# Windowed attention with global tokens and expert mixture, then a second layer

A Trainium2 kernel in raw Bass, and a series of changes to it. Each change is traced through the code, then its result is given.

The first layer runs eight pairs of heads and experts: seven trips of a hardware loop, then a last body with `more` False that has no next pair to prepare. In each of those seven trips PE writes 24 units, listed in `UNITS`, in turn into the two halves of the PSUM tensor `stage`, and ACT or DVE reads each one out. `stage_full` counts the written units, `stage_read_act` and `stage_read_dve` count the reads, and `stage_free` makes PE wait until the unit two places earlier has been read. Operands are split into a high part by ACT and a low part by DVE or Pool, and `three` multiplies them in three matmuls. Because the waits compare with fixed counts of 24, 18 or 6 per pair, units that are absent in the prologue or the last pair must be made up by extra increments.

## The inputs

The reference program's inputs, by name, type and shape:

~~~text
L0_attn_hidden_states: float32 [1, 1024, 256]
L0_attn_Wq: float32 [256, 2048]
L0_attn_Wk: float32 [256, 2048]
L0_attn_Wv: float32 [256, 2048]
L0_attn_Wo: float32 [2048, 256]
L0_ffn_router_weight: float32 [16, 256]
L0_ffn_router_bias: float32 [16]
L0_ffn_gate_up_proj: float32 [16, 256, 512]
L0_ffn_gate_up_proj_bias: float32 [16, 512]
L0_ffn_down_proj: float32 [16, 256, 256]
L0_ffn_down_proj_bias: float32 [16, 256]
L1_attn_Wk: float32 [256, 256]
L1_attn_Wv: float32 [256, 256]
L1_attn_Wr: float32 [256, 256]
L1_attn_time_decay: float32 [256]
L1_ffn_gate_w: float32 [16, 256]
L1_ffn_w_gate: float32 [16, 256, 176]
L1_ffn_w_up: float32 [16, 256, 176]
L1_ffn_w_down: float32 [16, 176, 256]
L1_ffn_sw_gate: float32 [256, 352]
L1_ffn_sw_up: float32 [256, 352]
L1_ffn_sw_down: float32 [352, 256]
~~~

## The kernel

This version passes the check below. Parts that the changes do not touch are left out, as marked.

~~~python
from contextlib import ExitStack
import concourse.bass as bass
from concourse import mybir
F32 = mybir.dt.float32
F32R = mybir.dt.float32r
BF16 = mybir.dt.bfloat16
U32 = mybir.dt.uint32
ALU = mybir.AluOpType
ACT = mybir.ActivationFunctionType
AX_X = mybir.AxisListType.X
P = 128
T, H = 1024, 256
NT, KC = T // P, H // P
HEADS, HD = 16, 128
PAIRS = HEADS // 2
WINDOW, GLOBALS = 64, 16
HALF = WINDOW // 2
SCALE = HD ** -0.5
WIN = P + WINDOW
KW = WIN + GLOBALS
VT = NT + 1
TP = VT * P
KB = WIN - P + GLOBALS
EXPERTS, FD, TOPK = 16, 256, 4
ALPHA, LIMIT = 1.702, 7.0
EPS = 1e-5
OUTSIDE = 1e30
UNITS = (["sg0", "gate00", "up00", "gate10", "up10", "q1", "k1", "down00", "down10",
          "sg1", "gate01", "up01", "gate11", "up11", "q0", "k0", "v0", "v1", "v2", "v3", "down01", "down11",
          "wo0", "wo1"])
NEXT = 6
LATE = 4
NU = len(UNITS)
BY_ACT = [u for u in UNITS if u[:2] in ("sg", "up")]
BY_DVE = [u for u in UNITS if u not in BY_ACT]
NA, ND = len(BY_ACT), len(BY_DVE)
V_TILES = [(0, 3), (3, 5), (5, 7), (7, 9)]
NS = 2 * NT
NP = NS + 1
GR = HALF + GLOBALS
NW = 10
ID = 176
IC = ID // 2
SD = 352
S_CHUNKS = [(0, 128), (128, 256), (256, 352)]
CAP = 128
GW = H + EXPERTS
NONE = 999.0
RING = ([(u, "dve") for u in ("wkT", "wvT", "wrT", "gwT", "xT00", "xT01", "xT10", "xT11", "logits")] +
# ... lines 50 to 54 left out
RNAMES = [u for u, _ in RING]
def after(i, per, n):
    return i * per + (per + n)
def full(i, u):
    return after(i, NU, UNITS.index(u) + 1)
def read_dve(i, u):
    return after(i, ND, BY_DVE.index(u) + 1)
def read_act(i, u):
    return after(i, NA, BY_ACT.index(u) + 1)
def ring_reads(u, reader):
    return sum(r == reader for _, r in RING[:RNAMES.index(u) + 1])
def build(nc, x, wq, wk, wv, wo, rw, rb, gup, gub, dnp, dnb, l1, out):
    with ExitStack() as ctx:
        def sb(name, shape, dt=F32, c=ctx):
            return c.enter_context(nc.sbuf_tensor(name, shape, dt))
        def sem(name):
            return ctx.enter_context(nc.semaphore(name))
# ... lines 72 to 169 left out
        pm = [ctx.enter_context(nc.psum_tensor("stage", [P, 2, T], F32)),
              ctx.enter_context(nc.psum_tensor("ps_s", [P, 512], F32)),
              ctx.enter_context(nc.psum_tensor("ps_t", [P, 512], F32)),
              ctx.enter_context(nc.psum_tensor("ps_o", [P, T], F32))]
# ... lines 174 to 177 left out
        def ring_of(u):
            return ring[RNAMES.index(u) % 4]
# ... lines 180 to 293 left out
        def stage_of(u):
            return stage[:, UNITS.index(u) % 2, :]
        def expert_pieces(b):
            gr_ = gu_raw[:].rearrange("p k (d s) -> p k s d", s=2)
            return [(guw[0][:, b, k], guw[1][:, b, k], gr_[:, k]) for k in range(KC)] + \
                   [(dnw[0][:, b], dnw[1][:, b], dn_raw[:])]
# ... lines 300 to 302 left out
        def _(sp):
# ... lines 304 to 308 left out
            with sp.Fori(0, PAIRS) as i:
                sp.wait_ge(stage_read_dve, read_dve(i - 1, "v3"))
                for n in range(2):
                    sp.dma_start(vb[n][0:WIN - P, :, :].bitcast(F32), vp[n][0:WIN - P, 1:VT, :].bitcast(F32))\
                        .then_inc(vb_ready, 16)
                    sp.dma_start(vb[n][WIN - P:KB, :, :].bitcast(F32),
                                 vp[n][HALF:HALF + GLOBALS, 0:1, :].bitcast(F32).broadcast_to([GLOBALS, NT, 2 * HD]))\
                        .then_inc(vb_ready, 16)
            sp.wait_ge(stage_read_dve, read_dve(PAIRS - 1, "wo1"))
            for n, w in enumerate((l1["Wk"], l1["Wv"], l1["Wr"])):
                sp.dma_start(kvr_raw[:, n, :, :], w.rearrange("(c p) d -> p c d", p=P)).then_inc(l1_loaded, 16)
# ... lines 320 to 327 left out
            def load(e, b):
                for n, w in enumerate((l1["w_gate"], l1["w_up"])):
                    sp.dma_start(eg_raw[:, b, :, n, :], w[e].rearrange("(k p) n -> p k n", p=P)).then_inc(ew_loaded[b], 16)
                sp.dma_start(ed_raw[:, b, :, :], l1["w_down"][e].rearrange("(c p) n -> p c n", p=IC)).then_inc(ew_loaded[b], 16)
# ... lines 332 to 341 left out
        def _(pool):
            seq = 0
            def step(ins):
                nonlocal seq
                ins.then_inc(pool_seq, 1)
                seq += 1
                pool.wait_ge(pool_seq, seq)
# ... lines 349 to 371 left out
            def load_expert(e):
                pool.dma_start(gu_raw[:], gup[e].rearrange("(k p) n -> p k n", p=P)).then_inc(ex_loaded, 16)
                pool.dma_start(dn_raw[:], dnp[e].rearrange("(c p) n -> p c n", p=P)).then_inc(ex_loaded, 16)
            def load_qkv(g):
                for n, w in enumerate((wq, wk, wv)):
                    pool.dma_start(qkv_raw[:, n, :, :], w.rearrange("(k p) (g n) -> g p k n", p=P, n=2 * HD)[g])\
                        .then_inc(qkv_loaded, 16)
            def load_wo(g):
                pool.dma_start(wo_raw[:], wo.rearrange("(g j d) n -> g d j n", j=2, d=HD)[g]).then_inc(wo_loaded, 16)
            def lows(i, n0, pieces):
                for n, piece in enumerate(pieces):
                    pool.wait_ge(w_hi, after(i, NW, n0 + n + 1))
                    nc.gpsimd.tensor_tensor(piece[1], piece[2], piece[0].bitcast(F32), ALU.subtract).then_inc(w_lo, 1)
                pool.wait_ge(w_lo, after(i, NW, n0 + len(pieces)))
# ... lines 386 to 408 left out
            weights(PAIRS - 1, 0)
            pool.wait_ge(stage_read_dve, read_dve(PAIRS - 1, "wo1"))
            step(nc.gpsimd.memset(before[:], 1.0))
            step(nc.gpsimd.affine_select(out=before[:], in_=before[:], compare_op=ALU.is_gt, fill=0.0,
# ... lines 413 to 422 left out
            def weights_lo(i, b):
                pool.wait_ge(ew_hi, after(i, 2, b + 1))
                nc.gpsimd.tensor_tensor(egw[1][:, b], eg_raw[:, b], egw[0][:, b].bitcast(F32), ALU.subtract)
                nc.gpsimd.tensor_tensor(edw[1][:, b], ed_raw[:, b], edw[0][:, b].bitcast(F32), ALU.subtract)\
                    .then_inc(ew_lo, 1)
# ... lines 428 to 431 left out
        def _(act):
# ... lines 433 to 443 left out
            def split_hi(i, n, piece):
                nc.scalar.activation(piece[0], piece[2], ACT.Copy).then_inc(w_hi, 1)
            def even_expert(i, n):
                if n == 0:
                    act.wait_ge(ex_loaded, i * 64 + 96)
                    act.wait_ge(stage_full, full(i, "down10"))
                split_hi(i, n, expert_pieces(0)[n])
            def next_qkv(i, n):
                if n == 0:
                    act.wait_ge(qkv_loaded, i * 48 + 96)
                    act.wait_ge(stage_full, full(i, "k1"))
                split_hi(i, n, qkv_pieces[n])
            def q_hi(i, j):
                act.wait_ge(stage_full, full(i, f"q{j}"))
                act.wait_ge(scores_full, after(i, NS, NT * (2 - j)))
                nc.scalar.activation(qT[0][:, HALF:HALF + T], stage_of(f"q{j}"), ACT.Copy, scale=-SCALE)\
                    .then_inc(qkv_hi, 1)
            def k_hi(i, j):
                act.wait_ge(stage_full, full(i, f"k{j}"))
                for dst, src in k_windows(kw[0], stage_of(f"k{j}")):
                    ins = nc.scalar.activation(dst, src, ACT.Copy)
                ins.then_inc(qkv_hi, 1)
            def v_hi(i, v):
                a, b = V_TILES[v]
                act.wait_ge(stage_full, full(i, f"v{v}"))
                if v == 0:
                    act.wait_ge(pv_done, after(i, NP, NP))
# ... lines 471 to 483 left out
            def body(i, more):
                def up_bias(c, j):
                    return ebias[:, 1, c, bass.ds(i * 2 + j, 1)]
                def exps(j, s):
                    n = NT * j + s
                    act.wait_ge(smax_done, after(i, NS, n + 1))
                    act.wait_ge(pt_full, after(i, NP, n - 1))
                    nc.scalar.activation(pr[:, n % 2, 0:KW], sm[:, n % 2, :], ACT.Exp, bias=nm[:, n % 2:n % 2 + 1],
                                         scale=-1.0, accum_out=rs[:, n % 2:n % 2 + 1]).then_inc(exp_done, 1)
                def global_exps(j):
                    rows = slice(HALF * j, HALF * j + GLOBALS)
                    act.wait_ge(gmin_done, after(i, 2, j + 1))
                    act.wait_ge(pt_full, after(i, NP, 0))
                    nc.scalar.activation(pg[rows, HALF:HALF + T], stage_of(f"sg{j}")[rows, :], ACT.Exp,
                                         bias=gm[rows, 0:1], scale=-1.0, accum_out=gs[rows, 0:1])\
                        .then_inc(stage_read_act, 1)
                def tanh(j, c):
                    act.wait_ge(stage_read_dve, read_dve(i, f"gate{c}{j}"))
                    act.wait_ge(h_ready, after(i, 4, 2 * j + c))
                    nc.scalar.activation(ff[:, 1], ff[:, 0], ACT.Tanh, scale=ALPHA / 2).then_inc(tanh_done, 1)
                def up(j, c):
                    act.wait_ge(stage_full, full(i, f"up{c}{j}"))
                    act.wait_ge(h_lo, after(i, 4, 2 * j + c))
                    nc.scalar.activation(ff[:, 2], stage_of(f"up{c}{j}"), ACT.Identity,
                                         bias=up_bias(c, j), scale=0.5).then_inc(stage_read_act, 1)
                def hidden_hi(j, c):
                    act.wait_ge(h_ready, after(i, 4, 2 * j + c + 1))
                    if c == 0:
                        act.wait_ge(stage_full, full(i - 1, "down11") if j == 0 else full(i, "down10"))
                    nc.scalar.activation(hh[0][:, c], ff[:, 2], ACT.Copy).then_inc(h_hi, 1)
                def probs_hi(n):
                    act.wait_ge(pt_full, after(i, NP, n + 1))
                    act.wait_ge(pv_done, after(i, NP, n - 1))
                    nc.scalar.activation(pT[0][:, n % 2, :], ps_t[:, 0:2 * P], ACT.Copy).then_inc(pt_hi, 1)
                def head(j):
                    for s in range(NT):
                        exps(j, s)
                        if s == 0:
                            global_exps(j)
                        for c in range(2):
                            if s == 3 + 4 * c:
                                tanh(j, c)
                            if s == 4 + 4 * c:
                                up(j, c)
                            if s == 6 + 4 * c:
                                hidden_hi(j, c)
                        if s:
                            probs_hi(NT * j + s - 1)
                        if j == 0:
                            if s < 3:
                                if s == 0:
                                    act.wait_ge(ex_loaded, i * 64 + 64)
                                    act.wait_ge(stage_full, full(i - 1, "down11"))
                                split_hi(i, s, expert_pieces(1)[s])
                            if s == 5:
                                act.wait_ge(wo_loaded, i * 16 + 16)
                                act.wait_ge(stage_full, after(i, NU, 0))
                                split_hi(i, 3, wo_piece)
                        elif more:
                            if s < 3:
                                next_qkv(i, s)
                            elif s in (4, 5, 6):
                                even_expert(i, s - 4)
                    up(j, 1)
                    probs_hi(NT * j + NT - 1)
                    hidden_hi(j, 1)
                    if j == 0 or more:
                        q_hi(i, 1 - j)
                        k_hi(i, 1 - j)
                    if j == 1:
                        act.wait_ge(pt_full, after(i, NP, NP))
                        nc.scalar.activation(pgT[:, :, 0, :], ps_t[:, 0:VT * GR].rearrange("p (t g) -> p t g", t=VT),
                                             ACT.Copy).then_inc(pt_hi, 1)
                    act.wait_ge(pv_done, after(i, NP, NT * (j + 1)))
                    if j == 0:
                        act.wait_ge(stage_full, after(i, NU, 0))
                    nc.scalar.activation(oT[0][:, j, GLOBALS:T], ps_o[:, GLOBALS:T], ACT.Copy).then_inc(out_hi, 1)
                def global_outputs():
                    act.wait_ge(pv_done, after(i, NP, NP))
                    nc.scalar.activation(og[:], ps_s[0:2 * GR, 0:2 * HD], ACT.Copy).then_inc(og_copied, 1)
                    if more:
                        v_hi(i, 0)
                        v_hi(i, 1)
# ... lines 567 to 581 left out
            def ring_hi_of(u, dst, src):
                act.wait_ge(ring_full, RNAMES.index(u) + 1)
                nc.scalar.activation(dst, src, ACT.Copy).then_inc(ring_hi, 1)
# ... lines 585 to 615 left out
            def expert_hi(i, b):
                act.wait_ge(ew_loaded[b], i * 48 + 48)
                act.wait_ge(f2_full, after(i, 2, b - 1))
                nc.scalar.activation(egw[0][:, b], eg_raw[:, b], ACT.Copy)
                nc.scalar.activation(edw[0][:, b], ed_raw[:, b], ACT.Copy).then_inc(ew_hi, 1)
# ... lines 621 to 673 left out
        def _(pe):
            for s_, per in ((stage_full, NU - NEXT - LATE), (scores_full, NS), (pt_full, NP), (pv_done, NP)):
                pe.sem_inc(s_, per)
            def three(out_, a, b, start, stop):
                nc.tensor.matmul(out_, a[0], b[0], start=start, stop=False, skip_group_check=True)
                nc.tensor.matmul(out_, a[0], b[1], start=False, stop=False, skip_group_check=True)
                return nc.tensor.matmul(out_, a[1], b[0], start=False, stop=stop, skip_group_check=True)
# ... lines 681 to 696 left out
                                              ident[0:EXPERTS, 0:EXPERTS])
            ins.then_inc(small_T, 1)
            pe.wait_ge(xT_lo, KC)
            pe.wait_ge(rwT_ready, 1)
            for t in range(NT):
                for k in range(KC):
                    a = [xT[n][:, k, HALF + t * P:HALF + (t + 1) * P] for n in range(2)]
                    ins = three(ps_t[:, t * EXPERTS:(t + 1) * EXPERTS], a, [rwT[n][:, k, :] for n in range(2)],
                                k == 0, k == KC - 1)
            ins.then_inc(logits_full, 1)
            def stage_free(i, u):
                n = UNITS.index(u) - 2
                last, i_ = UNITS[n], (i if n >= 0 else i - 1)
                pe.wait_ge(*((stage_read_act, read_act(i_, last)) if last in BY_ACT
                             else (stage_read_dve, read_dve(i_, last))))
            def project(i, u, parts, n_half=(0, 1), absent=0):
                o = stage_of(u)
                if 0 in n_half:
                    stage_free(i, u)
                for h in n_half:
                    for k in range(KC):
                        b = [xT[n][:, k, HALF + h * 512:HALF + (h + 1) * 512] for n in range(2)]
                        ins = three(o[:, h * 512:(h + 1) * 512], parts(k), b, k == 0, k == KC - 1)
                if 1 in n_half:
                    ins.then_inc(stage_full, 1 + absent)
            def project_qk(i, n, j):
                project(i, f"{'qk'[n]}{j}", lambda k: [qkvw[m][:, n, k, j * HD:(j + 1) * HD] for m in range(2)])
            def project_v(i, v):
                a, b = V_TILES[v]
                u = f"v{v}"
                stage_free(i, u)
                for t in range(a, b):
                    o = stage_of(u)[:, (t - a) * 2 * HD:(t - a + 1) * 2 * HD]
                    for k in range(KC):
                        ins = three(o, [xT[n][:, k, t * P:(t + 1) * P] for n in range(2)],
                                    [qkvw[n][:, 2, k, :] for n in range(2)], k == 0, k == KC - 1)
                ins.then_inc(stage_full, 3 if v == 3 and isinstance(i, int) else 1)
            pe.wait_ge(w_lo, after(-1, NW, 7))
            for n in range(2):
                project_qk(-1, n, 0)
            for v in range(4):
                project_v(-1, v)
            pe.wait_ge(scores_ready, 1)
            for t in range(NT):
                ins = nc.tensor.transpose(ps_o[0:EXPERTS, t * P:(t + 1) * P], scores[:, :, t], ident[:])
            ins.then_inc(scT_full, 1)
            pe.wait_ge(scT_ready, 1)
            pe.wait_ge(stage_read_dve, read_dve(-1, "v3"))
            for t in range(NT):
                ins = nc.tensor.matmul(stage[:, t // 4, (t % 4) * H:(t % 4 + 1) * H], scT[:, t * P:(t + 1) * P],
                                       dnb_sb[:], start=True, stop=True)
                if t % 4 == 3:
                    ins.then_inc(stage_full, 1)
            def body(i, more):
                def scores_of(j, s):
                    n = NT * j + s
                    pe.wait_ge(smax_done, after(i, NS, n))
                    three(ps_s[:, 0:KW], [qT[m][:, HALF + s * P:HALF + (s + 1) * P] for m in range(2)],
                          [kw[m][:, s, :] for m in range(2)], True, True).then_inc(scores_full, 1)
                def global_scores(j):
                    u = f"sg{j}"
                    stage_free(i, u)
                    for h in range(2):
                        ins = three(stage_of(u)[:, h * 512:(h + 1) * 512],
                                    [qT[n][:, HALF * (1 - j):HALF * (1 - j) + P] for n in range(2)],
                                    [kw[n][:, 4 * h:4 * h + 4, HALF:HALF + P] for n in range(2)], True, True)
                    ins.then_inc(stage_full, 1)
                def expert_piece(j, s):
                    u = ("gate0", "up0", "gate1", "up1")[s // 2]
                    g, c = (0 if u[0] == "g" else 1), int(u[-1])
                    if s == 0:
                        pe.wait_ge(w_lo, after(i, NW, 0 if j == 0 else 3))
                    project(i, f"{u}{j}", lambda k: [guw[n][:, j, k, g, c * P:(c + 1) * P] for n in range(2)],
                            (s % 2,), NEXT if j == 1 and s == NT - 1 and not more else 0)
                def down(j):
                    pe.wait_ge(h_lo, after(i, 4, 2 * j + 2))
                    for q in range(2):
                        u = f"down{q}{j}"
                        stage_free(i, u)
                        for t in range(4):
                            tt = 4 * q + t
                            for c in range(2):
                                ins = three(stage_of(u)[:, t * H:(t + 1) * H],
                                            [hh[n][:, c, tt * P:(tt + 1) * P] for n in range(2)],
                                            [dnw[n][:, j, c, :] for n in range(2)], c == 0, c == 1)
                        ins.then_inc(stage_full, 1)
                def transposed(n):
                    pe.wait_ge(p_norm, after(i, NS, n + 1))
                    pe.wait_ge(pt_lo, after(i, NP, n))
# ... lines 786 to 802 left out
                def head(j):
                    pe.wait_ge(stage_read_dve, read_dve(i, "k1") if j else read_dve(i - 1, "k0"))
                    for s in range(NT):
                        scores_of(j, s)
                        if s == 0:
                            global_scores(j)
                        expert_piece(j, s)
                        if s >= 1:
                            transposed(NT * j + s - 1)
                        if s >= 2:
                            weighted_values(j, s - 2)
                    if j == 1 and more:
                        pe.wait_ge(w_lo, after(i, NW, 7))
                    if j == 0 or more:
                        project_qk(i, 0, 1 - j)
                    transposed(NT * j + NT - 1)
                    weighted_values(j, NT - 2)
                    if j == 0 or more:
                        project_qk(i, 1, 1 - j)
                    if j == 1:
                        pe.wait_ge(pt_lo, after(i, NP, NS))
                        pe.wait_ge(pg_ready, after(i, 2, 2))
                        pe.sem_inc(held, 1)
                        for t in range(VT):
                            ins = nc.tensor.transpose(ps_t[:, t * GR:(t + 1) * GR], pg[:, t * P:(t + 1) * P],
                                                      ident[0:GR, 0:GR])
                        ins.then_inc(pt_full, 1)
                    weighted_values(j, NT - 1)
                def global_values():
                    pe.wait_ge(pt_lo, after(i, NP, NP))
                    for t in range(VT):
                        for n in range(2):
                            ins = nc.tensor.matmul(ps_s[0:2 * GR, 0:2 * HD],
                                                   pgT[:, t].rearrange("p n g -> p (n g)"), vp[n][:, t, :],
                                                   start=t == 0 and n == 0, stop=t == VT - 1 and n == 1,
                                                   skip_group_check=True)
                    ins.then_inc(pv_done, 1)
# ... lines 840 to 842 left out
                        ins = nc.tensor.matmul(ps_t[:, j * GLOBALS:(j + 1) * GLOBALS], og[:, j * HD:(j + 1) * HD],
                                               og_sum[:, j, :], start=True, stop=True)
                    ins.then_inc(gcols_full, 1)
                head(0)
                down(0)
                head(1)
                if more:
                    project_v(i, 0)
                global_values()
                if more:
                    project_v(i, 1)
                global_columns()
                if more:
                    project_v(i, 2)
                    project_v(i, 3)
                down(1)
                pe.wait_ge(w_lo, after(i, NW, 4))
                pe.wait_ge(out_lo, after(i, 3, 3))
                for q in range(2):
                    u = f"wo{q}"
                    stage_free(i, u)
                    for t in range(4):
                        tt = 4 * q + t
                        for j in range(2):
                            ins = three(stage_of(u)[:, t * H:(t + 1) * H],
                                        [oT[n][:, j, tt * P:(tt + 1) * P] for n in range(2)],
                                        [wow[n][:, j, :] for n in range(2)], j == 0, j == 1)
                    ins.then_inc(stage_full, 1)
            with pe.Fori(0, PAIRS - 1) as i:
                body(i, True)
            body(PAIRS - 1, False)
            for s_, per in ((g_full, 2), (xt_full, 2), (sb_full, 4), (f1_full, 2), (mt_full, 2), (f2_full, 2),
                            (sc_done, 2)):
                pe.sem_inc(s_, per)
            def ring_free(u):
                n = RNAMES.index(u) - 4
                if n >= 0:
                    last, reader = RING[n]
                    pe.wait_ge(ring_act if reader == "act" else ring_dve, ring_reads(last, reader))
            pe.wait_ge(stage_read_dve, read_dve(PAIRS - 1, "wo1"))
            pe.wait_ge(l1_loaded, 9 * 16)
            for n, u in enumerate(("wkT", "wvT", "wrT")):
# ... lines 885 to 909 left out
            ins.then_inc(ring_full, 1)
            def ring_project(u, w, parts, shift, h):
                ring_free(u)
                for k in range(KC):
                    b = [x2T[n][:, k, shift + h * 512:shift + (h + 1) * 512] for n in range(2)]
                    ins = three(ring_of(u)[0:w, :], parts(k), b, k == 0, k == KC - 1)
                ins.then_inc(ring_full, 1)
# ... lines 917 to 932 left out
            def shared(c, h):
                lo, hi = S_CHUNKS[c]
                for g, u in enumerate(("sg", "su")):
                    ring_project(f"{u}{c}{h}", hi - lo, lambda k: [sgu[m][:, g, k, lo:hi] for m in range(2)], 1, h)
# ... lines 937 to 976 left out
                def slots_row(h):
                    pe.wait_ge(pmt_ready, after(i, 4, 2 * b + h))
                    pe.sem_inc(held, 1)
                    nc.tensor.matmul(ps_b, sel[:, bass.ds(i * 2 + b, 1), :].rearrange("p a c -> p (a c)"),
                                     slotT[:, h * 512:(h + 1) * 512], start=True, stop=True).then_inc(sb_full, 1)
# ... lines 982 to 1034 left out
        def _(dve):
# ... lines 1036 to 1040 left out
            def step(ins):
                nonlocal seq
                ins.then_inc(vseq, 1)
                seq += 1
                dve.wait_ge(vseq, seq)
            V = nc.vector
# ... lines 1047 to 1054 left out
            def layer_norm(xn, sq):
# ... lines 1056 to 1060 left out
                step(V.memset(small[:, 0:1], 0.0))
                V.tensor_scalar(sd[:, 0], mv[:, :, 1], EPS, None, ALU.add).then_inc(sqrt_done, 1)
                dve.wait_ge(sqrt_done, sq)
                step(V.reciprocal(sd[:, 2], sd[:, 1]))
                step(V.tensor_tensor(sd[:, 3], sd[:, 0], sd[:, 2], ALU.mult))
                step(V.tensor_tensor(sd[:, 2], sd[:, 3], sd[:, 1], ALU.add))
                step(V.tensor_scalar(sd[:, 3], sd[:, 2], 0.5, None, ALU.mult))
                step(V.reciprocal(sd[:, 2], sd[:, 3]))
# ... lines 1069 to 1082 left out
            step(V.tensor_scalar(ebias[:, 1], ps_s[:, b0 + 2 * EXPERTS:b0 + 4 * EXPERTS].rearrange(
                "p (c e) -> p c e", c=2), 1.0, 0.5, ALU.add, ALU.mult))
            def q_lo(i, j):
                dve.wait_ge(qkv_hi, after(i, 8, 3 - 2 * j))
                V.scalar_tensor_tensor(qT[1][:, HALF:HALF + T], stage_of(f"q{j}"), -SCALE,
                                       qT[0][:, HALF:HALF + T].bitcast(F32), ALU.mult, ALU.subtract)\
                    .then_inc(stage_read_dve, 1)
            def k_lo(i, j):
                dve.wait_ge(qkv_hi, after(i, 8, 4 - 2 * j))
                for (hi, src), (lo, _) in zip(k_windows(kw[0], stage_of(f"k{j}")), k_windows(kw[1], stage_of(f"k{j}"))):
                    ins = V.tensor_tensor(lo, src, hi.bitcast(F32), ALU.subtract)
                ins.then_inc(stage_read_dve, 1)
            def v_lo(i, v):
                a, b = V_TILES[v]
                dve.wait_ge(qkv_hi, after(i, 8, 5 + v))
                src = stage_of(f"v{v}")[:, 0:(b - a) * 2 * HD].rearrange("p (t n) -> p t n", n=2 * HD)
                V.tensor_tensor(vp[1][:, a:b, :], src, vp[0][:, a:b, :].bitcast(F32), ALU.subtract)\
                    .then_inc(stage_read_dve, 3 if v == 3 and isinstance(i, int) else 1)
            q_lo(-1, 0)
            k_lo(-1, 0)
            for v in range(4):
                v_lo(-1, v)
            dve.wait_ge(consts, 2)
            dve.wait_ge(logits_full, 1)
            step(V.tensor_tensor(lg[:], ps_t[:, 0:NT * EXPERTS].rearrange("p (t e) -> p t e", t=NT),
                                 rb_bc[:].unsqueeze(1).broadcast_to([P, NT, EXPERTS]), ALU.add))
            for t in range(NT):
                V.max(top8[:, t, :], lg[:, t, :])
            step(V.memset(small[:, 0:1], 0.0))
            for t in range(NT):
                V.max_index(topi[:, t, :], top8[:, t, :], lg[:, t, :])
            V.tensor_tensor(topw[:], top8[:, :, 0:TOPK], top8[:, :, 0:1].broadcast_to([P, NT, TOPK]),
                            ALU.subtract).then_inc(top_sub, 1)
            step(V.memset(small[:, 0:1], 0.0))
            step(V.tensor_copy(topif[:], topi[:, :, 0:TOPK]))
            dve.wait_ge(top_exp, 1)
            step(V.tensor_reduce(rsum[:], topw[:], AX_X, ALU.add))
            step(V.reciprocal(rsum[:], rsum[:]))
            step(V.tensor_tensor(topw[:], topw[:], rsum[:].unsqueeze(2).broadcast_to([P, NT, TOPK]), ALU.mult))
            sc_te = scores[:].rearrange("p e t -> p t e")
            for n in range(TOPK):
                dst = sc_te if n == 0 else onehot[:]
                step(V.tensor_tensor(dst, iota16[:].unsqueeze(1).broadcast_to([P, NT, EXPERTS]),
                                     topif[:, :, n:n + 1].broadcast_to([P, NT, EXPERTS]), ALU.is_equal))
                step(V.tensor_tensor(dst, dst, topw[:, :, n:n + 1].broadcast_to([P, NT, EXPERTS]), ALU.mult))
                if n:
                    step(V.tensor_tensor(sc_te, sc_te, onehot[:], ALU.add))
            V.memset(small[:, 0:1], 0.0).then_inc(scores_ready, 1)
            dve.wait_ge(scT_full, 1)
            V.tensor_copy(scT, ps_o[0:EXPERTS, :]).then_inc(scT_ready, 1)
            for q in range(2):
                dve.wait_ge(stage_full, full(-1, f"wo{q}"))
                V.tensor_tensor(acc[:, 4 * q:4 * q + 4, :], acc[:, 4 * q:4 * q + 4, :],
                                stage_of(f"wo{q}").rearrange("p (t h) -> p t h", h=H), ALU.add)\
                    .then_inc(stage_read_dve, 1)
            def body(i, more):
                def smax(j, s):
                    n = NT * j + s
                    dve.wait_ge(scores_full, after(i, NS, n + 1))
                    dve.wait_ge(exp_done, after(i, NS, n - 1))
                    dve.sem_inc(held, 1)
                    V.tensor_tensor_reduce(sm[:, n % 2, :], ps_s[:, 0:KW],
                                           mask[:, 0 if s == 0 else 2 if s == NT - 1 else 1, :],
                                           1.0, 3e38, ALU.add, ALU.min, nm[:, n % 2:n % 2 + 1]).then_inc(smax_done, 1)
                def normalise(n):
                    dve.wait_ge(exp_done, after(i, NS, n + 1))
# ... lines 1149 to 1152 left out
                def probs_lo(n):
                    dve.wait_ge(pt_hi, after(i, NP, n + 1))
                    V.tensor_tensor(pT[1][:, n % 2, :], ps_t[:, 0:2 * P], pT[0][:, n % 2, :].bitcast(F32),
                                    ALU.subtract).then_inc(pt_lo, 1)
                def global_min(j):
                    rows = slice(HALF * j, HALF * j + GLOBALS)
                    dve.wait_ge(stage_full, full(i, f"sg{j}"))
                    V.tensor_reduce(gm[rows, 0:1], stage_of(f"sg{j}")[rows, :], AX_X, ALU.min).then_inc(gmin_done, 1)
                def global_normalise(j):
                    rows = slice(HALF * j, HALF * j + GLOBALS)
                    dve.wait_ge(stage_read_act, read_act(i, f"sg{j}"))
                    V.reciprocal(gr[rows, 0:1], gs[rows, 0:1]).then_inc(grecip_done, 1)
                    dve.wait_ge(grecip_done, after(i, 2, j + 1))
                    V.tensor_scalar(pg[rows, HALF:HALF + T], pg[rows, HALF:HALF + T], gr[rows, 0:1], None,
                                    ALU.mult).then_inc(pg_ready, 1)
                def gate(j, c):
                    dve.wait_ge(stage_full, full(i, f"gate{c}{j}"))
                    V.tensor_scalar(ff[:, 0], stage_of(f"gate{c}{j}"), ebias[:, 0, c, bass.ds(i * 2 + j, 1)], LIMIT,
                                    ALU.add, ALU.min)\
                        .then_inc(stage_read_dve, 1 + NEXT if j == 1 and c == 1 and not more else 1)
                def glu(j, c):
                    dve.wait_ge(tanh_done, after(i, 4, 2 * j + c + 1))
                    V.scalar_tensor_tensor(ff[:, 1], ff[:, 1], 1.0, ff[:, 0], ALU.add, ALU.mult).then_inc(glu_done, 1)
                def hidden(j, c):
                    e = 2 * j + c
                    dve.wait_ge(stage_read_act, read_act(i, f"up{c}{j}"))
                    V.tensor_scalar(ff[:, 2], ff[:, 2], (LIMIT + 1) / 2, (1 - LIMIT) / 2, ALU.min, ALU.max)\
                        .then_inc(clip_done, 1)
                    dve.wait_ge(glu_done, after(i, 4, e + 1))
                    dve.wait_ge(clip_done, after(i, 4, e + 1))
                    V.tensor_tensor(ff[:, 2], ff[:, 2], ff[:, 1], ALU.mult).then_inc(h_ready, 1)
                def hidden_lo(j, c):
                    dve.wait_ge(h_hi, after(i, 4, 2 * j + c + 1))
                    V.tensor_tensor(hh[1][:, c], ff[:, 2], hh[0][:, c].bitcast(F32), ALU.subtract).then_inc(h_lo, 1)
                def head(j):
                    for s in range(NT):
                        smax(j, s)
                        if s in (2, 6):
                            gate(j, s // 4)
                        if s == 4:
                            glu(j, 0)
                        normalise(NT * j + s)
                        if s == 0:
                            global_min(j)
                        if s == 1:
                            global_normalise(j)
                        if s == 5:
                            hidden(j, 0)
                        if s == 7:
                            hidden_lo(j, 0)
                        if s:
                            probs_lo(NT * j + s - 1)
                    glu(j, 1)
                    probs_lo(NT * j + NT - 1)
                    hidden(j, 1)
                    if j == 0 or more:
                        q_lo(i, 1 - j)
                    hidden_lo(j, 1)
                    if j == 0 or more:
                        k_lo(i, 1 - j)
                    if j == 1:
                        dve.wait_ge(pt_hi, after(i, NP, NP))
                        V.tensor_tensor(pgT[:, :, 1, :], ps_t[:, 0:VT * GR].rearrange("p (t g) -> p t g", t=VT),
                                        pgT[:, :, 0, :].bitcast(F32), ALU.subtract).then_inc(pt_lo, 1)
                    dve.wait_ge(out_hi, after(i, 3, j + 1))
                    V.tensor_tensor(oT[1][:, j, GLOBALS:T], ps_o[:, GLOBALS:T], oT[0][:, j, GLOBALS:T].bitcast(F32),
                                    ALU.subtract).then_inc(out_lo, 1)
                def down(j):
                    for q in range(2):
                        dve.wait_ge(stage_full, full(i, f"down{q}{j}"))
                        dve.wait_ge(stage_read_dve, after(i, ND, 0) if j == 0 else read_dve(i, "down10"))
                        for t in range(4):
                            tt = 4 * q + t
                            ins = V.scalar_tensor_tensor(acc[:, tt, :], stage_of(f"down{q}{j}")[:, t * H:(t + 1) * H],
                                                         scores[:, bass.ds(i * 2 + j, 1), tt], acc[:, tt, :],
                                                         ALU.mult, ALU.add)
                        ins.then_inc(stage_read_dve, 1)
                head(0)
                down(0)
                head(1)
                if more:
                    v_lo(i, 0)
                    v_lo(i, 1)
                dve.wait_ge(out_hi, after(i, 3, 3))
                V.tensor_tensor(oT[1][:, :, 0:GLOBALS], ps_t[:, 0:2 * GLOBALS].rearrange("p (j c) -> p j c", j=2),
                                oT[0][:, :, 0:GLOBALS].bitcast(F32), ALU.subtract).then_inc(out_lo, 1)
                if more:
                    v_lo(i, 2)
                    v_lo(i, 3)
                down(1)
                dve.wait_ge(stage_read_dve, read_dve(i, "down11"))
                for q in range(2):
                    dve.wait_ge(stage_full, full(i, f"wo{q}"))
                    V.tensor_tensor(acc[:, 4 * q:4 * q + 4, :], acc[:, 4 * q:4 * q + 4, :],
                                    stage_of(f"wo{q}").rearrange("p (t h) -> p t h", h=H), ALU.add)\
                        .then_inc(stage_read_dve, 1)
            with dve.Fori(0, PAIRS - 1) as i:
                body(i, True)
            body(PAIRS - 1, False)
            for s_, per in ((pm_ready, 2), (xgt_lo, 2), (pmt_ready, 4), (gs2_done, 2), (mid_ready, 2), (mt_lo, 2),
                            (eo_lo, 2), (wsc_ready, 2)):
                dve.sem_inc(s_, per)
            dve.wait_ge(stage_read_dve, read_dve(PAIRS - 1, "wo1"))
            layer_norm(xn2, 4)
            V.memset(x2T[0][:, :, 0:1].bitcast(F32), 0.0)
            V.memset(slotT[:], 0.0)
            V.memset(x2T[1][:, :, 0:1].bitcast(F32), 0.0).then_inc(zeros2, 1)
            def ring_lo(u, dst, src, hi):
                dve.wait_ge(ring_hi, [v for v, r in RING if r == "dve"].index(u) + 1)
                V.tensor_tensor(dst, src, hi.bitcast(F32), ALU.subtract).then_inc(ring_dve, 1)
# ... lines 1263 to 1312 left out
            V.scalar_tensor_tensor(slot_te, ring_of("pos")[:, 0:NT * EXPERTS].rearrange("p (t e) -> p t e", t=NT),
                                   -NONE, chosen[:], ALU.add, ALU.mult).then_inc(ring_dve, 1)
            dve.wait_ge(ring_dve, ring_reads("pos", "dve"))
            V.tensor_scalar(slot[:], slot[:], NONE, None, ALU.add).then_inc(slots_ready, 1)
            def shared_lo(n):
                c, h = n // 2, n % 2
# ... lines 1319 to 1323 left out
            def shared_unit(n):
# ... lines 1325 to 1327 left out
                V.scalar_tensor_tensor(st[0:w, n % 2], st[0:w, n % 2], 1.0, ring_of(f"sg{c}{h}")[0:w, :],
                                       ALU.add, ALU.mult).then_inc(ring_dve, 1)
                dve.wait_ge(ring_dve, ring_reads(f"sg{c}{h}", "dve"))
                dve.wait_ge(ring_full, RNAMES.index(f"su{c}{h}") + 1)
# ... lines 1332 to 1349 left out
            def slot_matrix(e, b):
                row = slot[:, e, :] if isinstance(e, int) else slot[:, bass.ds(e, 1), :].rearrange("p a t -> p (a t)")
                V.tensor_tensor(pmat[:, b], iota_c[:].unsqueeze(1).broadcast_to([P, NT, CAP]),
                                row.unsqueeze(2).broadcast_to([P, NT, CAP]), ALU.is_equal).then_inc(pm_ready, 1)
# ... lines 1354 to 1371 left out
            def step2(i, b, last):
# ... lines 1373 to 1381 left out
                def transposed(h):
                    dve.wait_ge(sb_full, after(i, 4, 2 * b + h + 1))
                    dve.wait_ge(sc_done, after(i, 2, b - 1))
                    V.tensor_scalar(pmT[:, b, h * 512:(h + 1) * 512], ps_b, iota_p[:, 0:1], None, ALU.is_equal)\
                        .then_inc(pmt_ready, 1)
                transposed(0)
                dve.wait_ge(tanh2_done, after(i, 2, n))
                V.scalar_tensor_tensor(gs2[:], tt2[:], 1.0, ps_f[:, 0:ID], ALU.add, ALU.mult).then_inc(gs2_done, 1)
                dve.wait_ge(gs2_done, after(i, 2, n))
                dve.wait_ge(wsc_ready, after(i, 2, n))
# ... lines 1392 to 1405 left out
            for q in range(2):
                dve.wait_ge(y_done, q + 1)
                V.tensor_tensor(acc[:, 4 * q:4 * q + 4, :], acc[:, 4 * q:4 * q + 4, :], y[:, 4 * q:4 * q + 4, :],
                                ALU.add).then_inc(out_ready, 1)
_INS = ['L0_attn_hidden_states', 'L0_attn_Wq', 'L0_attn_Wk', 'L0_attn_Wv', 'L0_attn_Wo', 'L0_ffn_router_weight',
        'L0_ffn_router_bias', 'L0_ffn_gate_up_proj', 'L0_ffn_gate_up_proj_bias', 'L0_ffn_down_proj',
# ... lines 1412 to 1414 left out
def kernel(**inputs):
# ... lines 1416 to 1420 left out
    for name in _INS + _L1:
        a = np.ascontiguousarray(inputs[name])
        arrays[f"in_{name}"] = a
        aps[name] = nc.dram_tensor(f"in_{name}", a.shape, mybir.dt.from_np(a.dtype), kind="ExternalInput").ap()
    out = nc.dram_tensor("out_x", (1, T, H), F32, kind="ExternalOutput").ap()
# ... lines 1426 to 1429 left out
~~~

## The check

Each version is built for the chip and then run in the instruction-level simulator with its race detector on. The run must end, and the outputs must be finite and agree with the reference within bounds. A version can fail by a data race (a PSUM bank conflict among them), a semaphore race, a deadlock, NaN or inf, wrong values, a read of memory that it has not written, or a refusal by the build. The simulator fills memory that was never written with NaN and refuses most reads of bytes that still belong to an earlier tile.

## Change 1, to the kernel above

~~~diff
--- before.py
+++ after.py
@@ -1168,8 +1168,7 @@
                 def gate(j, c):
                     dve.wait_ge(stage_full, full(i, f"gate{c}{j}"))
                     V.tensor_scalar(ff[:, 0], stage_of(f"gate{c}{j}"), ebias[:, 0, c, bass.ds(i * 2 + j, 1)], LIMIT,
-                                    ALU.add, ALU.min)\
-                        .then_inc(stage_read_dve, 1 + NEXT if j == 1 and c == 1 and not more else 1)
+                                    ALU.add, ALU.min).then_inc(stage_read_dve, 1)
                 def glu(j, c):
                     dve.wait_ge(tanh_done, after(i, 4, 2 * j + c + 1))
                     V.scalar_tensor_tensor(ff[:, 1], ff[:, 1], 1.0, ff[:, 0], ALU.add, ALU.mult).then_inc(glu_done, 1)
@@ -1239,6 +1238,8 @@
                 if more:
                     v_lo(i, 2)
                     v_lo(i, 3)
+                else:
+                    dve.sem_inc(stage_read_dve, NEXT)
                 down(1)
                 dve.wait_ge(stage_read_dve, read_dve(i, "down11"))
                 for q in range(2):
~~~

The change makes `gate` always add one to `stage_read_dve`, and in the last pair adds the `NEXT` counts for the absent units by `dve.sem_inc` just before `down(1)`. Two things are to be checked: whether all DVE reads counted in `stage_read_dve` before those units have completed when `dve.sem_inc` runs, and whether nothing DVE waits for before that point needs those counts.

In the last pair `read_dve(7, "gate11")` is 7 * 18 + 18 + 8 = 152, and `gate(1, 1)` now brings `stage_read_dve` to that value. `dve.sem_inc` is a sequencer operation, which by the Trainium skill's page "PSUM — Partial Sum Buffer" does not wait for earlier engine work to complete. But DVE has already passed `glu(1, 1)`, which waits for the pair's fourth `tanh_done`. ACT issues that `tanh` behind `act.wait_ge(stage_read_dve, read_dve(i, f"gate{c}{j}"))`, so 152 had landed with every earlier read in it, and the six counts give 158.

The values 153 to 158 are wanted by PE's `stage_free`: `down01` waits for `v2` at 157, `down11` for `v3` at 158. Both stand in PE's `down(1)`. DVE's last wait before the increment is the third `out_hi`, for data that PE puts in `ps_t` in `global_columns()`, called ahead of `down(1)`. DVE's own earlier wait on `stage_read_dve`, in `down(0)`, asks for 144. Neither side blocks the other, and `down01` overwrites its half only after `gate11` was read.

Verdict: it passes the check.

Result: the version passed the check.

## Change 2, to the kernel above

~~~diff
--- before.py
+++ after.py
@@ -767,7 +767,7 @@
                     if s == 0:
                         pe.wait_ge(w_lo, after(i, NW, 0 if j == 0 else 3))
                     project(i, f"{u}{j}", lambda k: [guw[n][:, j, k, g, c * P:(c + 1) * P] for n in range(2)],
-                            (s % 2,), NEXT if j == 1 and s == NT - 1 and not more else 0)
+                            (s % 2,))
                 def down(j):
                     pe.wait_ge(h_lo, after(i, 4, 2 * j + 2))
                     for q in range(2):
@@ -855,6 +855,8 @@
                 if more:
                     project_v(i, 2)
                     project_v(i, 3)
+                else:
+                    pe.sem_inc(stage_full, NEXT)
                 down(1)
                 pe.wait_ge(w_lo, after(i, NW, 4))
                 pe.wait_ge(out_lo, after(i, 3, 3))
~~~

The change takes the last pair's `NEXT` extra counts of `stage_full` off the final `expert_piece` matmul and adds them by `pe.sem_inc` just before `down(1)`. Two things are to be checked: whether the count of `up11` has landed in `stage_full` before `pe.sem_inc` runs, and whether no wait that must be met before PE gets there needs the moved counts.

In the last pair `full(7, "up11")` is 7 * 24 + 24 + 14 = 206, and the last `expert_piece` matmul now adds the single count that reaches it. Later PE passes `pe.wait_ge(pt_lo, after(i, NP, NS))`, the pair's sixteenth `probs_lo`. That DVE instruction waits for `probs_hi(15)`, which ACT issues after `up(1, 1)`, and `up` opens with `act.wait_ge(stage_full, full(i, f"up{c}{j}"))`. A met `pt_lo` wait thus proves that 206 had landed, so the sequencer's `pe.sem_inc` cannot overtake the count of `up11`.

The six counts stand for 207 to 212, the units `q0` to `v3`. With `more` False, ACT skips `q_hi`, `k_hi` and `v_hi` for them, and DVE skips the matching low parts. The first wait above 206 is DVE's `down(1)`, which asks for 213. The `pt_lo` and `pg_ready` counts that PE needs come from DVE's `head(1)`, ahead of that wait. After the increment the value is 212, `down01` makes 213, and `down11`, `wo0` and `wo1` end at 216, which is `full(7, "wo1")`.

Verdict: it passes the check.

Result: the version passed the check.

## Change 3, on top of change 2

~~~diff
--- before.py
+++ after.py
@@ -736,6 +736,7 @@
                 project_qk(-1, n, 0)
             for v in range(4):
                 project_v(-1, v)
+            pe.sem_inc(stage_full, 2)
             pe.wait_ge(scores_ready, 1)
             for t in range(NT):
                 ins = nc.tensor.transpose(ps_o[0:EXPERTS, t * P:(t + 1) * P], scores[:, :, t], ident[:])
@@ -855,8 +856,6 @@
                 if more:
                     project_v(i, 2)
                     project_v(i, 3)
-                else:
-                    pe.sem_inc(stage_full, NEXT)
                 down(1)
                 pe.wait_ge(w_lo, after(i, NW, 4))
                 pe.wait_ge(out_lo, after(i, 3, 3))
~~~

The change removes the last pair's `pe.sem_inc(stage_full, NEXT)` and adds `pe.sem_inc(stage_full, 2)` after the prologue's `project_v` calls. Two things are to be checked: whether `stage_full` reaches `full(i, u)` only once unit `u` is in `stage`, and whether in the last pair it still reaches the values that DVE's `down(1)` and the `wo0` and `wo1` reads wait for.

PE starts `stage_full` at `NU - NEXT - LATE` = 14. `q0`, `k0`, `v0` and `v1` raise it to 18, `v2` to 19, and `v3`, whose matmul already adds 3, to 22. The new line follows `project_v(-1, 3)`, and PE's last wait before it is `stage_free` for `v3`, on the read of `v1`. That proves 18 and nothing about `v2`. By the Trainium skill's page "PSUM — Partial Sum Buffer", a sequencer operation waits only until earlier matmuls are dispatched, so the two counts can land on 18 and make 20. `v_hi` for `i = -1`, `v = 2` waits for `full(-1, "v2")` = 19. Either the matmul of `v2` or the bare increment can release it, and ACT may copy `stage` while PE is still writing `v2`.

The last pair is broken too, but long after this prologue wait. The prologue ends at 26, seven trips make 194, fourteen units 208, and `down01` and `down11` reach 210. DVE's `down(1)` waits for 213, while PE's `wo0` waits for DVE's read of `down01`.

Verdict: it fails with a semaphore race.

Result: the version failed with a semaphore race.

~~~text
SemaphoreRace: Activation (I-399) waits for semaphore $122 stage_full >= 19, which can be met by PE (I-1335) (incremented it to 19) and also by PE (I-1349) (incremented it to 24): on hardware the wait may pass after either.
~~~

## Change 4, to the kernel above

~~~diff
--- before.py
+++ after.py
@@ -518,7 +518,7 @@
                 def head(j):
                     for s in range(NT):
                         exps(j, s)
-                        if s == 0:
+                        if s == 1:
                             global_exps(j)
                         for c in range(2):
                             if s == 3 + 4 * c:
~~~

The change moves ACT's `global_exps(j)` from step 0 of `head(j)` to step 1, after the second `exps`. Two things are to be checked: whether all that ACT waits for before the moved call can happen without the `stage_read_act` count of `sg{j}`, and whether `stage_read_act` still counts `sg{j}` before `up0{j}`, as `stage_free` and `global_normalise` assume.

ACT's `exps(j, 1)` waits for `smax_done` of `smax(j, 1)` and for `pt_full` up to transpose 8j - 1, which belongs to earlier work. DVE issues `smax(j, 1)` after `global_min(j)` and before `global_normalise(j)`, its first wait on the count of `sg{j}`. `smax(j, 1)` needs PE's `scores_of(j, 1)`. Before that PE runs `global_scores(j)` and `expert_piece(j, 0)`, whose `stage_free` waits name `wo0` and `wo1` of the pair before, or `down00` and `down10`, all DVE reads. PE first wants `sg{j}` for `up0{j}`, in `expert_piece(j, 2)`, behind `scores_of(j, 1)`. The split that ACT now does earlier waits for loaded weights and for `down11` of the pair before or for `k1`, both already computed. So ACT reaches `global_exps(j)` at step 1.

On ACT, `up(j, 0)` stands at step 4 and `up(j, 1)` after the loop. `stage_read_act` still counts `sg0`, `up00`, `up10`, `sg1`, `up01`, `up11`, the order of `BY_ACT`. `stage_free` and `global_normalise` therefore still see the `sg{j}` count only when that `Exp` has completed.

Verdict: it passes the check.

Result: the version passed the check.

## Change 5, on top of change 1

~~~diff
--- before.py
+++ after.py
@@ -709,7 +709,7 @@
                 last, i_ = UNITS[n], (i if n >= 0 else i - 1)
                 pe.wait_ge(*((stage_read_act, read_act(i_, last)) if last in BY_ACT
                              else (stage_read_dve, read_dve(i_, last))))
-            def project(i, u, parts, n_half=(0, 1), absent=0):
+            def project(i, u, parts, n_half=(0, 1)):
                 o = stage_of(u)
                 if 0 in n_half:
                     stage_free(i, u)
@@ -718,7 +718,7 @@
                         b = [xT[n][:, k, HALF + h * 512:HALF + (h + 1) * 512] for n in range(2)]
                         ins = three(o[:, h * 512:(h + 1) * 512], parts(k), b, k == 0, k == KC - 1)
                 if 1 in n_half:
-                    ins.then_inc(stage_full, 1 + absent)
+                    ins.then_inc(stage_full, 1)
             def project_qk(i, n, j):
                 project(i, f"{'qk'[n]}{j}", lambda k: [qkvw[m][:, n, k, j * HD:(j + 1) * HD] for m in range(2)])
             def project_v(i, v):
@@ -730,12 +730,13 @@
                     for k in range(KC):
                         ins = three(o, [xT[n][:, k, t * P:(t + 1) * P] for n in range(2)],
                                     [qkvw[n][:, 2, k, :] for n in range(2)], k == 0, k == KC - 1)
-                ins.then_inc(stage_full, 3 if v == 3 and isinstance(i, int) else 1)
+                ins.then_inc(stage_full, 1)
             pe.wait_ge(w_lo, after(-1, NW, 7))
             for n in range(2):
                 project_qk(-1, n, 0)
             for v in range(4):
                 project_v(-1, v)
+            pe.sem_inc(stage_full, 2)
             pe.wait_ge(scores_ready, 1)
             for t in range(NT):
                 ins = nc.tensor.transpose(ps_o[0:EXPERTS, t * P:(t + 1) * P], scores[:, :, t], ident[:])
@@ -767,7 +768,7 @@
                     if s == 0:
                         pe.wait_ge(w_lo, after(i, NW, 0 if j == 0 else 3))
                     project(i, f"{u}{j}", lambda k: [guw[n][:, j, k, g, c * P:(c + 1) * P] for n in range(2)],
-                            (s % 2,), NEXT if j == 1 and s == NT - 1 and not more else 0)
+                            (s % 2,))
                 def down(j):
                     pe.wait_ge(h_lo, after(i, 4, 2 * j + 2))
                     for q in range(2):
@@ -855,6 +856,8 @@
                 if more:
                     project_v(i, 2)
                     project_v(i, 3)
+                else:
+                    pe.sem_inc(stage_full, NEXT)
                 down(1)
                 pe.wait_ge(w_lo, after(i, NW, 4))
                 pe.wait_ge(out_lo, after(i, 3, 3))
@@ -1097,11 +1100,12 @@
                 dve.wait_ge(qkv_hi, after(i, 8, 5 + v))
                 src = stage_of(f"v{v}")[:, 0:(b - a) * 2 * HD].rearrange("p (t n) -> p t n", n=2 * HD)
                 V.tensor_tensor(vp[1][:, a:b, :], src, vp[0][:, a:b, :].bitcast(F32), ALU.subtract)\
-                    .then_inc(stage_read_dve, 3 if v == 3 and isinstance(i, int) else 1)
+                    .then_inc(stage_read_dve, 1)
             q_lo(-1, 0)
             k_lo(-1, 0)
             for v in range(4):
                 v_lo(-1, v)
+            dve.sem_inc(stage_read_dve, 2)
             dve.wait_ge(consts, 2)
             dve.wait_ge(logits_full, 1)
             step(V.tensor_tensor(lg[:], ps_t[:, 0:NT * EXPERTS].rearrange("p (t e) -> p t e", t=NT),
~~~

The change replaces the extra increments for absent units on `project`, `project_v` and `v_lo` instructions with separate `pe.sem_inc` and `dve.sem_inc` calls. Two things are to be checked: whether the prologue's `v2` and `v3` counts are in `stage_full` before its two extra counts can satisfy a `v_hi` wait, and whether `stage_read_dve` reaches `read_dve(-1, "v3")` only after `v_lo(-1, 3)` completes.

Each `project_v` call now adds one count. From the initial 14, `q0`, `k0`, `v0` and `v1` reach 18, `v2` makes 19, `v3` makes 20, and `pe.sem_inc(stage_full, 2)` follows. Between the matmuls of `v2` and that line PE waits only in `stage_free` for `v3`, on the read of `v1`, which proves 18. The Trainium skill's page "PSUM — Partial Sum Buffer" says that a sequencer operation waits for dispatch, not completion, of earlier matmuls. The increment can therefore turn 18 into 20 with `v2` still in flight. `v_hi` for `i = -1`, `v = 2` waits for 19, so it can pass on the bare increment and read a half of `stage` that PE is still writing.

`dve.sem_inc(stage_read_dve, 2)` likewise stands directly behind `v_lo(-1, 3)` with no wait between. Its two counts can stand in for that instruction's one, so SP's first wait for `read_dve(-1, "v3")` = 14 may pass before `vp[1][:, 7:9]` is written. This second fault comes later, because `v_lo(-1, 2)` and `v_lo(-1, 3)` themselves wait for ACT's `qkv_hi` counts.

Verdict: it fails with a semaphore race.

Result: the version failed with a semaphore race.

~~~text
SemaphoreRace: Activation (I-399) waits for semaphore $122 stage_full >= 19, which can be met by PE (I-1335) (incremented it to 19) and also by PE (I-1349) (incremented it to 22): on hardware the wait may pass after either.
~~~
